# A change to a kernel

A Trainium2 kernel in raw Bass. Each change is traced through the code before it is run; then its result is given, and at the end why.

## The inputs

From the reference program:

~~~python
kernel_name = 'mk_gnn_resnorm_d1_gnn_r8_727a1e'
~~~

The reference program's inputs, by name, type and shape:

~~~text
x: float32 [12500, 128]
src: int32 [212500]
dst: int32 [212500]
edge_attr_16: float32 [212500, 16]
L0_gnn_ee_w1: float32 [16, 128]
L0_gnn_ee_b1: float32 [128]
L0_gnn_ee_g1: float32 [128]
L0_gnn_ee_bb1: float32 [128]
L0_gnn_ee_w2: float32 [128, 128]
L0_gnn_ee_b2: float32 [128]
L0_gnn_mlp_w1: float32 [128, 128]
L0_gnn_mlp_b1: float32 [128]
L0_gnn_mlp_g1: float32 [128]
L0_gnn_mlp_bb1: float32 [128]
L0_gnn_mlp_w2: float32 [128, 128]
L0_gnn_mlp_b2: float32 [128]
L0_gnn_mlp_g2: float32 [128]
L0_gnn_mlp_bb2: float32 [128]
~~~

## The kernel

This version passes the check below. Parts that the changes do not touch are left out, as marked.

~~~python
from contextlib import ExitStack
import numpy as np
import concourse.bass as bass
from concourse import mybir
F32, F32R, I32, BF16 = mybir.dt.float32, mybir.dt.float32r, mybir.dt.int32, mybir.dt.bfloat16
ALU = mybir.AluOpType
ACT = mybir.ActivationFunctionType
AX_X = mybir.AxisListType.X
P = 128
N, E, D, ED = 12500, 212500, 128, 16
EPS = 1e-5
GROUP_TILES = 8
GROUP_EDGES = GROUP_TILES * P
GROUPS = -(-E // GROUP_EDGES)
TILES = GROUPS * GROUP_TILES
WINDOW = 96
SLIM = 16
QUARTERS = 4
NEAR = 64
NARROW = 11
SPAN = 104
SPLITS = 3
BLOCKS = 100
LIST = 20
LISTS = BLOCKS // LIST
LIST_COLS = LIST * NARROW
GATHER = (6, 5, 5, 5)
STREAMS = len(GATHER)
GATHER_AT = (0, 6, 11, 16, 21)
DENSE = 11
SETS = (DENSE + 1) // 2
MATCHES = ((0, 4), (4, 8), (8, DENSE))
PACKS_AT = (0, 4, 8, 11, 14, 17, LIST)
MIXED_TILES = GATHER_AT[-1] + DENSE
# ... lines 35 to 37 left out
PAIR = 2
# ... lines 39 to 47 left out
CHUNK = 512
CHUNKS = N // CHUNK
TAIL = N - CHUNKS * CHUNK
PER = 4
MIXED = TILES // MIXED_TILES
# ... lines 53 to 55 left out
ROW_GROUPS = MIXED_TILES // GROUP_TILES
GROUP_SETS = GROUP_TILES // QUARTERS
ROW_ENDS = MIXED_TILES + ROW_GROUPS + STREAMS + 1
ALL_TILES = TILES
# ... lines 60 to 62 left out
RING = 3
# ... lines 64 to 69 left out
def wait(engine, semaphore, value):
    if isinstance(value, int) and value <= 0:
        return
    engine.wait_ge(semaphore, value)
def build(nc, a):
    with ExitStack() as ctx:
        def sb(name, shape, dt=F32):
            return ctx.enter_context(nc.sbuf_tensor(name, shape, dt))
# ... lines 78 to 82 left out
        def carve(k, cols, parts=P):
            taken[k] += cols
            assert taken[k] <= (k + 1) * STRIDE
            return flat[0:parts, taken[k] - cols:taken[k]]
# ... lines 87 to 92 left out
        gram1 = carve(0, ED)
        gram = carve(0, P)
        rowvec = carve(0, 3 * D).rearrange("p (k d) -> p k d", k=3)
        bnrow = carve(0, 5 * D).rearrange("p (k d) -> p k d", k=5)
# ... lines 97 to 103 stand in the diff
        src_low = flat[:, NT:NT + DENSE * MIXED]
        assert NT + DENSE * MIXED <= SPLIT_AT
        h_split = flat[:, SPLIT_AT:SPLIT_AT + BLOCKS * SPLITS * D // 2].bitcast(BF16)
        rows = carve(1, 4 * GROUP_TILES * D).rearrange("p (s n) -> p s n", s=4)
        onehot = carve(1, 2 * GROUP_TILES * WINDOW).rearrange("p (s t w) -> p s t w", s=2, w=WINDOW)
        stage_x = carve(1, 4 * CHUNK).rearrange("p (s n) -> p s n", s=4)
# ... lines 110 to 119 stand in the diff
        near_rows = carve(1, GATHER_AT[-1] * D).rearrange("p (t d) -> p t d", d=D)
        low_match = carve(1, 2 * DENSE * P // 2).bitcast(BF16).rearrange("p (v t n) -> p v t n", v=2, t=DENSE)
        near_onehot = carve(1, 2 * GATHER[0] * NEAR).rearrange("p (s t w) -> p s t w", s=2, w=NEAR)
        match = carve(1, DENSE * LIST_COLS // 2).bitcast(BF16).rearrange("p (t n) -> p t n", t=DENSE)
# ... lines 124 to 126 left out
        rel = sb("rel", [P, ALL_TILES])
# ... lines 128 to 130 left out
        eps = sb("eps", [P, 1])
# ... lines 132 to 143 left out
        mean_col = sb("mean_col", [ED, 1])
        cov = sb("cov", [ED, ED])
        cov1 = sb("cov1", [ED, ED])
# ... lines 147 to 153 stand in the diff
        place_col = sb("place_col_sb", [P, 2])
        wide = sb("wide", [P, 4])
        rounds_i = sb("rounds_i", [1, 1], I32)
# ... lines 157 to 163 left out
        summed = sb("summed", [P, 2, CHUNK])
        iota = summed[:, 0, 0:WINDOW]
# ... lines 166 to 168 left out
        center = sb("center_sb", [P, P])
        src_dense = spare[:, 2 * DENSE * MIXED:3 * DENSE * MIXED].bitcast(I32)
        ln_squares, ln_root, ln_rstd = (ln[:, m * 8 * PER:(m + 1) * 8 * PER].rearrange("p (s k) -> p s k", s=8) for m in range(3))
        bits_of = [spare[:, k * DENSE * MIXED:(k + 1) * DENSE * MIXED].bitcast(I32) for k in range(2)]
        counts_flat = counts_even[:].rearrange("p b w -> p (b w)")
        rests = [summed[:, 0, :], summed[:, 1, :], counts_flat[:, 0:2 * CHUNK].bitcast(F32),
                 counts_flat[:, 2 * CHUNK:4 * CHUNK].bitcast(F32)]
# ... lines 176 to 182 stand in the diff
            sem(n) for n in ("weights_in", "dst_in", "groups_in", "base_out", "base_in"))
        gram_in = [sem(f"gram_in{s}") for s in range(GRAM_SLOTS)]
        gram_done, ones_set, wide_ready, edge_made, ends, place_in, tile_in = (
            sem(n) for n in ("gram_done", "ones_set", "wide_ready", "edge_made", "ends", "place_in", "tile_in"))
        base_ready, step, pe_step, cleared = sem("base_ready"), sem("step"), sem("pe_step"), sem("cleared")
        root_ready, spread = sem("root_ready"), sem("spread")
        WEIGHTS = 16 + 7
        with nc.Block() as block:
            @block.sync
            def _(sp):
# ... lines 193 to 201 left out
                sp.dma_start(table[0:MIXED, 1, 0:MIXED_EDGES].bitcast(I32), a["dst_mixed"]).then_inc(groups_in, 16)
# ... lines 203 to 209 left out
            def _(act):
# ... lines 211 to 225 left out
                act.dma_start(base_dram[0:GROUPS].rearrange("(r j) -> r j", j=ROW_GROUPS), least[:, at:at + ROW_GROUPS]
                              ).then_inc(base_out, 16)
                at += ROW_GROUPS
                act.dma_start(base_dram[GROUPS:SPAN_AT].rearrange("(r j) -> r j", j=STREAMS), least[:, at:at + STREAMS]
                              ).then_inc(base_out, 16)
                at += STREAMS
                act.dma_start(base_dram[SPAN_AT:DENSE_AT].rearrange("(r o) -> r o", o=1), least[:, at:at + 1]
                              ).then_inc(base_out, 16)
                act.dma_start(base_dram[DENSE_AT:BASES].rearrange("(r t) -> r t", t=DENSE),
# ... lines 235 to 251 stand in the diff
                act.wait_ge(spread, 1)
                act.dma_start(tile_base, tiles_dram.rearrange("(o t) -> o t", o=1).broadcast_to([P, ALL_TILES])
                              ).then_inc(tile_in, 16)
                act.wait_ge(pe_step, 4)
                act.activation(bnrow[:, 2, :], ps[:, 7, 0:D], ACT.Sqrt, bias=eps[:]).then_inc(root_ready, 1)
            @block.gpsimd
# ... lines 258 to 264 stand in the diff
                pool.memset(ones_bf[:], 1.0).then_inc(cleared, 1)
                pool.memset(table[:, 0, 0:NT], 0.0).then_inc(cleared, 1)
                pool.wait_ge(base_ready, 2)
                pool.memset(table[:, 1, 0:NT], 0.0).then_inc(cleared, 1)
            @block.tensor
            def _(pe):
                def gram_slot(n, s, i):
                    pe.wait_ge(gram_in[s], 16 * (i + 1))
                    for b in range(GRAM_BLOCKS):
                        mm = pe.matmul(ps[:, 0, 0:P + 1], gram_rows[:, s, b, 0:P], gram_rows[:, s, b, :],
                                       start=(n == 0 and b == 0), stop=True, skip_group_check=True)
                    mm.then_inc(gram_done, 1)
                pe.wait_ge(ones_set, 1)
# ... lines 278 to 304 left out
            def _(dve):
                steps = [0]
                def link(ins):
                    steps[0] += 1
                    ins.then_inc(step, 1)
# ... lines 310 to 312 left out
                for k, (op, far) in enumerate(((ALU.min, least), (ALU.max, most))):
# ... lines 314 to 317 left out
                    dve.tensor_reduce(far[:, at:at + ROW_GROUPS],
                                      far[:, 0:MIXED_TILES].rearrange("r (j t) -> r j t", j=ROW_GROUPS), AX_X, op)
                    at += ROW_GROUPS
                    for j in range(STREAMS):
# ... lines 322 to 328 stand in the diff
                dve.wait_ge(base_ready, 2)
                dve.tensor_tensor(most[:], most[:], least[:], ALU.subtract)
                dve.tensor_copy(rel[:], dst_i).then_inc(spread, 1)
                dve.wait_ge(spread, 1)
                at = 0
                for last, width in ((GATHER_AT[-1], SLIM), (MIXED_TILES, NARROW), (MIXED_TILES + ROW_GROUPS, WINDOW),
                                    (ROW_ENDS - 1, NEAR), (ROW_ENDS, SPAN)):
                    ins = dve.tensor_scalar(most[:, at:last], most[:, at:last], float(width), None, ALU.is_ge)
                    at = last
                ins.then_inc(spread, 1)
                dve.wait_ge(cleared, 3)
                dve.wait_ge(spread, 2)
                dve.tensor_reduce(wide[0:MIXED, 0:1], most[:], AX_X, ALU.max).then_inc(spread, 1)
                dve.wait_ge(wide_ready, 1)
                dve.tensor_scalar(wide[:, 1:2], ps[:, 6, 0:1], 0.5, None, ALU.is_ge).then_inc(spread, 1)
                dve.wait_ge(spread, 4)
                dve.tensor_scalar(wide[:, 2:3], wide[:, 1:2], -1.0, 1.0, ALU.mult, ALU.add).then_inc(spread, 1)
# ... lines 346 to 356 stand in the diff
                dve.tensor_scalar(place[:], place[:], wide[:, 2:3], place_col[:, 0:1], ALU.mult, ALU.add)
                for first, last, width in ((SPAN_AT, BASES, NARROW), (GROUPS, SPAN_AT, NEAR), (0, GROUPS, SLIM)):
                    dve.tensor_scalar(base[:, first:last], base[:, first:last], wide[:, 2:3], float(width),
                                      ALU.mult, ALU.subtract)
# ... lines 361 to 374 left out
                link(dve.tensor_scalar(cov1[:], ps[0:ED, 4, 0:ED], 1.0 / E, None, ALU.mult))
                link(dve.tensor_tensor(cov[:], cov1[:], ps[0:ED, 5, 0:ED], ALU.subtract))
                dve.wait_ge(pe_step, 3)
# ... lines 378 to 383 stand in the diff
                link(dve.tensor_tensor(bnrow[:, 2, :], ps[:, 7, D:2 * D], rowvec[:, 0, :], ALU.add))
                link(dve.tensor_tensor(bnrow[:, 3, :], rowvec[:, 0, :], bnrow[:, 2, :], ALU.subtract))
                link(dve.tensor_tensor(bnrow[:, 4, :], bnrow[:, 3, :], bnrow[:, 1, :], ALU.mult))
                link(dve.tensor_tensor(ee_shift, bnrow[:, 4, :], rowvec[:, 2, :], ALU.add))
# ... lines 388 to 396 left out
        high_done, parts_done, features_done, clamped, onehot_done, sums_done, added, sums_kept, placed = (
            sem(n) for n in ("high_done", "parts_done", "features_done", "clamped", "onehot_done", "sums_done", "added",
# ... lines 399 to 401 left out
        matched, listed, list_kept, packed, splits_summed, folded, dense_added, keyed, prepared, padded_counts = (
            sem(n) for n in ("matched", "listed", "list_kept", "packed", "splits_summed", "folded", "dense_added", "keyed",
# ... lines 404 to 406 left out
        round_sems = [*ea_in, high_done, parts_done, features_done, clamped, onehot_done, sums_done, added, sums_kept, placed,
# ... lines 408 to 410 left out
        def open_round(windows):
            with nc.Block() as block:
# ... lines 413 to 417 left out
                def _(dve):
                    at = 0
                    for first, last, views, width in windows:
                        dve.tensor_scalar(base_i[:, at:at + last - first], base[0:1, first:last], float(width), float(N),
                                          ALU.add, ALU.min)
                        for view in views:
                            dve.tensor_scalar(view, view, -float(width), None, ALU.add)
                        at += last - first
# ... lines 426 to 442 stand in the diff
                b = 2 * (u % 2)
                dve.tensor_tensor(edge_rows[:, u % 2, :, 0:D],
                                  ps[:, b:b + 2, :].rearrange("p b (t d) -> p (b t) d", d=D),
                                  ee_negshift[:].unsqueeze(1).broadcast_to([P, GROUP_TILES, D]), ALU.max
                                  ).then_inc(clamped, 1)
            def add_window(g, u):
                at = dve.value_load(base_i[0:1, bass.ds(g, 1)], min_val=0, max_val=NT - WINDOW)
# ... lines 450 to 462 stand in the diff
                        make_onehot(i * BODY + u + 1, u + 1)
                        clamp(i * BODY + u + 1, u + 1)
                    place_groups(i * BODY + u, u)
# ... lines 466 to 473 stand in the diff
            with dve.Fori(1, BODIES - 1) as i:
                body(i)
            body(BODIES - 1, last=True)
            add_window(GROUPS - 1, BODY - 1)
        nc.all_engine_barrier()
        rounds = nc.values_load(rounds_i[0:1, 0:1], min_val=1, max_val=ROUNDS_ALL)
        with nc.Fori(0, rounds):
            open_round([(0, GROUPS, [rel[:, 0:TILES]], SLIM)])
            with nc.Block() as block:
# ... lines 483 to 496 left out
                def _(act):
                    def high(i, u):
                        if u % 2 == 0:
                            act.wait_ge(ea_in[u // 2], 16 * PARTS * (i + 1))
                        wait(act, parts_done, i * BODY + (u - 1))
                        act.activation(ea_high[:, u % 2, :], ea[:, u // 2, (u % 2) * GROUP_COLS:(u % 2 + 1) * GROUP_COLS],
                                       ACT.Copy, scale=low_rows[:, 0:1]).then_inc(high_done, 1)
# ... lines 504 to 511 stand in the diff
                                high(i, u + 2)
                            elif not last:
# ... lines 514 to 522 left out
                def _(pool):
                    def split(i, u):
                        wait(pool, features_done, i * BODY + (u - 1))
                        pool.wait_ge(high_done, i * BODY + u + 1)
                        pool.tensor_tensor(ea_parts[:, u % 2, :],
                                           ea[:, u // 2, (u % 2) * GROUP_COLS:(u % 2 + 1) * GROUP_COLS],
                                           ea_high[:, u % 2, :].bitcast(F32), ALU.subtract).then_inc(parts_done, 1)
# ... lines 530 to 540 left out
                def _(pe):
                    def features(g, u):
                        wait(pe, clamped, g - 1)
                        pe.wait_ge(parts_done, g + 1)
                        for pair in range(GROUP_TILES // PAIR):
                            mm = pe.matmul(ps[:, 2 * (u % 2) + pair // 2, (pair % 2) * PAIR * D:(pair % 2 + 1) * PAIR * D],
                                           ea_parts[:, u % 2, pair * P:(pair + 1) * P], ee_w1parts[:],
                                           start=True, stop=True)
                        mm.then_inc(features_done, 1)
                    def sums(g, u):
                        wait(pe, sums_kept, g - 1)
# ... lines 552 to 573 stand in the diff
                            if not (last and u == BODY - 1):
                                features(g + 1, u + 1)
                            sums(g, u)
                            if not (first and u == 0):
# ... lines 578 to 604 left out
        def over_chunks(engine, step_of, slots=2):
# ... lines 606 to 634 left out
        with nc.Block() as block:
            @block.sync
            def _(sp):
                def load(c, s, n):
                    wait(sp, h_ready, c - 3)
                    sp.dma_start(stage_x[:, s % 4, 0:n], a["x_t"][:, bass.ds(c * CHUNK, n)]).then_inc(x_in[s % 4], 16)
                def store(c, s, n):
                    sp.wait_ge(h_copied, c + 1)
                    sp.dma_start(rows_of(h_dram, c, n), staged_rows[0:n // PER, s % 4, :]).then_inc(h_out[s % 4], 16)
                sp.dma_start(wide_iota, a["iota"]).then_inc(wide_iota_in, 16)
# ... lines 645 to 648 left out
            def _(pe):
                def project(c, s, n):
                    wait(pe, h_half, c - 3)
                    pe.matmul(ps[:, s % 4, 0:n], ee_w2[:], table[:, 0, bass.ds(c * CHUNK, n)], start=True, stop=True
                              ).then_inc(projected, 1)
                def turn_h(c, s, n):
                    pe.wait_ge(h_ready, c + 1)
                    pe.wait_ge(edge_made, 2)
                    wait(pe, high_kept, c - 3)
                    wait(pe, rest_ready, c - 3)
                    turn(pe, 4 + s % 4, staged_h[:, s % 4, :], CHUNK).then_inc(turned, 1)
# ... lines 660 to 662 left out
            def _(dve):
                def combine(c, s, n):
                    dve.wait_ge(projected, c + 1)
                    wait(dve, turned, c - 3)
                    wait(dve, h_kept, c - 3)
# ... lines 668 to 677 left out
                def rest(c, s, n):
                    dve.wait_ge(high_kept, c + 1)
                    wait(dve, low_kept, c - 3)
                    dve.tensor_tensor(in_blocks(rests[s % 4]), in_blocks(ps[:, 4 + s % 4, :]), splits_of(c, 0),
                                      ALU.subtract).then_inc(rest_ready, 1)
                dve.wait_ge(edge_made, 1)
                dve.tensor_tensor(per_edge[:], ps[:, 7, 0:1], colvec[:, 0:1], ALU.add).then_inc(edge_made, 1)
                dve.tensor_tensor(rel[:], rel[:], tile_base, ALU.add).then_inc(bits, 1)
# ... lines 686 to 708 left out
            def _(act):
                def keep(c, s, n):
                    act.wait_ge(h_ready, c + 1)
                    act.copy(table[:, 0, bass.ds(c * CHUNK, n)], staged_h[:, s % 4, 0:n]).then_inc(h_kept, 1)
                def copy_rows(c, s, n):
                    act.wait_ge(turned, c + 1)
                    wait(act, h_out[s % 4], uses(c, s % 4, 4))
                    act.copy(staged_rows[:, s % 4, :], ps[:, 4 + s % 4, :]).then_inc(h_copied, 1)
                    act.copy(splits_of(c, 0), in_blocks(ps[:, 4 + s % 4, :])).then_inc(high_kept, 1)
                lagging(act, [keep, between, copy_rows], slots=8)
        LIST_BANKS, PACK_BANKS = (1, 2, 3), (5, 7)
# ... lines 720 to 726 left out
        with nc.Fori(0, rounds):
            open_round([(GROUPS, SPAN_AT, gathered_rel, NEAR),
                        (SPAN_AT, DENSE_AT, [dense_rel], NARROW)])
            with nc.Block() as block:
# ... lines 731 to 743 left out
                def _(pool):
                    def gather(g, u, v):
                        wait(pool, sums_done, g - (STREAMS - 1))
# ... lines 747 to 761 left out
                def _(pe):
                    def list_set(s, v, c, k):
                        p = c * SETS + k
                        pe.wait_ge(matched, s * MATCHED + c * len(MATCHES) + k // 2 + 1)
                        wait(pe, list_kept, bank_freed(s, p))
                        for t in set_of(k):
                            mm = pe.matmul(ps[:, LIST_BANKS[p % RING], (t % 2) * LIST_COLS:(t % 2 + 1) * LIST_COLS],
                                           low_match[:, v, t, :], match[:, t, :], start=True, stop=True)
                        mm.then_inc(listed, 1)
                    def pack(s, v, c, k):
# ... lines 772 to 776 left out
                        for b in range(PACKS_AT[k], PACKS_AT[k + 1]):
                            j = c * LIST + b
                            mm = pe.matmul(ps[:, PACK_BANKS[v], 0:SPLITS * D], counts[(v * LISTS + c) % 2][:, b, :],
# ... lines 780 to 783 left out
                    def sums(s, u):
# ... lines 785 to 788 left out
                        for t in range(GATHER[u]):
                            mm = pe.matmul(ps[:, 4 + 2 * (u % 2), 0:NEAR], near_rows[:, GATHER_AT[u] + t, :],
# ... lines 791 to 841 left out
                def _(dve):
                    def make_onehot(s, u):
                        wait(dve, sums_done, s * STREAMS + (u - 1))
                        at, tiles = tiles_at(s, u), GATHER[u]
                        dve.tensor_tensor(near_onehot[:, u % 2, 0:tiles, :],
                                          ps[:, 0, 0:NEAR].unsqueeze(1).broadcast_to([P, tiles, NEAR]),
                                          rel[:, bass.ds(at, tiles)].unsqueeze(2).broadcast_to([P, tiles, NEAR]),
                                          ALU.is_equal).then_inc(onehot_done, 1)
# ... lines 850 to 854 left out
                    def match_low(s, v, m):
                        first, last = MATCHES[m]
                        wait(dve, listed, (s - 1) * LISTED)
# ... lines 858 to 861 left out
                    def match_list(s, v, c, m):
                        first, last = MATCHES[m]
                        dve.wait_ge(keyed, s + 1)
                        wait(dve, listed, s * LISTED + (c * SETS + (last + 1) // 2 - SETS))
                        dve.tensor_tensor(match[:, first:last, :],
                                          ps[:, 0, 0:LIST_COLS].unsqueeze(1).broadcast_to([P, last - first, LIST_COLS]),
                                          keys[:, v, c, first:last].unsqueeze(2).broadcast_to([P, last - first, LIST_COLS]),
                                          ALU.is_equal).then_inc(matched, 1)
                    def add_window(s, u, denses):
# ... lines 871 to 873 left out
                        wait(dve, added, g)
                        wait(dve, dense_added, denses)
                        here = table[:, 0, bass.ds(at, NEAR)]
                        dve.tensor_tensor(here, here, ps[:, 4 + 2 * (u % 2), 0:NEAR], ALU.add).then_inc(added, 1)
                    def add_span(s, v, windows):
                        at = dve.value_load(base_i[0:1, bass.ds(s + NEAR_GROUPS, 1)], min_val=0, max_val=N)
                        dve.wait_ge(folded, s + 1)
                        dve.wait_ge(added, windows)
                        wait(dve, dense_added, s)
                        here = table[:, 0, bass.ds(at, SPAN)]
                        dve.tensor_tensor(here, here, ps[:, PACK_BANKS[v], SPLITS * D:SPLITS * D + SPAN], ALU.add
                                          ).then_inc(dense_added, 1)
                    def sum_splits(s, v):
                        wait(dve, folded, s)
# ... lines 888 to 890 left out
                        dve.tensor_reduce(quarters, ps[:, PACK_BANKS[v], 0:SPLITS * D].rearrange("p (k d) -> p d k", k=SPLITS),
                                          AX_X, ALU.add).then_inc(splits_summed, 1)
# ... lines 893 to 922 left out
                    dve.tensor_scalar(bits_of[1], src_dense, 9, None, ALU.arith_shift_right).then_inc(prepared, 1)
                    dve.wait_ge(prepared, 1)
                    dve.tensor_copy(src_low, bits_of[0]).then_inc(prepared, 1)
                    dve.tensor_scalar(key, bits_of[1], float(PER * NARROW), None, ALU.mult)
                    dve.wait_ge(prepared, 2)
                    dve.tensor_scalar(bits_of[0], src_dense, PER - 1, None, ALU.bitwise_and).then_inc(prepared, 1)
                    dve.wait_ge(prepared, 3)
                    dve.scalar_tensor_tensor(key, bits_of[0], float(NARROW), key, ALU.mult, ALU.add
                                             ).then_inc(prepared, 1)
# ... lines 932 to 934 left out
                    dve.wait_ge(prepared, 4)
                    dve.tensor_scalar(t1, dense_rel, float(NARROW), None, ALU.is_lt).then_inc(prepared, 1)
                    dve.wait_ge(prepared, 5)
                    dve.scalar_tensor_tensor(t2, dense_rel, 0.0, t1, ALU.is_ge, ALU.mult)
                    dve.scalar_tensor_tensor(key_of, dense_rel, 1.0, key_of, ALU.add, ALU.add).then_inc(prepared, 1)
                    dve.wait_ge(prepared, 6)
                    dve.tensor_tensor(key_of, key_of, t2, ALU.mult).then_inc(prepared, 1)
                    dve.wait_ge(prepared, 7)
                    dve.tensor_scalar(key_of, key_of, 1.0, None, ALU.subtract).then_inc(prepared, 1)
                    dve.wait_ge(prepared, 8)
                    for some in counts:
                        ins = dve.memset(some[:, :, DENSE * NARROW:], 0.0)
                    ins.then_inc(padded_counts, 1)
# ... lines 948 to 965 left out
        staged_out, staged_relu = rows[:, :, 0:CHUNK], rows[:, :, CHUNK:2 * CHUNK]
        for layer in range(2):
            weight, bias = (mlp_w1, 1) if layer == 0 else (mlp_w2, 4)
            source, out = (z, y1) if layer == 0 else (y1, y2)
            with nc.Block() as block:
                @block.tensor
                def _(pe, layer=layer, weight=weight, source=source):
                    def dense(c, s, n):
                        wait(pe, kept[layer][s % 2], by_parity(c - BANKS, s))
# ... lines 975 to 980 left out
                def _(act, layer=layer, bias=bias, source=source, out=out):
                    def relu(c, s, n):
                        wait(act, made[1], c - 3)
                        act.activation(staged_relu[:, s % 4, 0:n], source[:, bass.ds(c * CHUNK, n)], ACT.Relu,
                                       bias=bn_col[:, 0, 3:4], scale=bn_col[:, 0, 1:2]).then_inc(relued, 1)
                    def keep(c, s, n):
# ... lines 987 to 989 left out
                        act.activation(out[:, bass.ds(c * CHUNK, n)], ps[:, s, 0:n], ACT.Identity,
                                       bias=colvec[:, bias:bias + 1]).then_inc(kept[layer][s % 2], 2)
# ... lines 992 to 996 left out
                def _(dve, layer=layer, bias=bias, out=out):
                    def keep(c, s, n):
# ... lines 999 to 1001 left out
                        dve.tensor_scalar(out[:, bass.ds(c * CHUNK, n)], ps[:, s, 0:n],
                                          colvec[:, bias:bias + 1], None, ALU.add).then_inc(kept[layer][1], 2)
                    def measure(c, s, n):
                        dve.wait_ge(kept[layer][s % 2], by_parity(c, s))
                        dve.bn_stats(bn_parts[:, bass.ds(c, 1), :].rearrange("p o s -> p (o s)"),
                                     out[:, bass.ds(c * CHUNK, n)]).then_inc(stats[layer], 1)
# ... lines 1008 to 1010 left out
                    def link(ins):
                        k[0] += 1
                        ins.then_inc(ready[layer], 1)
# ... lines 1014 to 1024 left out
        relu2, residual, centered, squared, measured, rooted, inverted, normed = (
            sem(n) for n in ("relu2", "residual", "centered", "squared", "measured", "rooted", "inverted", "normed"))
        squares = table[:, 1, 0:4 * CHUNK].rearrange("p (s n) -> p s n", s=4)
        with nc.Block() as block:
            @block.sync
            def _(sp):
                def load(c, s, n):
                    wait(sp, residual, c - 3)
                    sp.dma_start(stage_x[:, s % 4, 0:n], a["x_t"][:, bass.ds(c * CHUNK, n)]).then_inc(xr_in[s % 4], 16)
                def store(c, s, n):
                    sp.wait_ge(normed, c + 1)
                    sp.dma_start(rows_of(a["out"], c, n), staged_out[0:n // PER, s % 4, :]).then_inc(out_done[s % 4], 16)
# ... lines 1037 to 1041 left out
            @block.gpsimd
            def _(pool):
                def add_x(c, s, n):
# ... lines 1045 to 1051 stand in the diff
            def _(pe):
# ... lines 1053 to 1060 stand in the diff
            @block.vector
            def _(dve):
                def by_row(v):
                    return v.rearrange("p (k d) -> p k d", k=PER)
                def measure(c, s, n):
                    q = n // PER
                    dve.wait_ge(squared, c + 1)
# ... lines 1068 to 1076 stand in the diff
                    dve.wait_ge(out_done[s % 4], uses(c, s % 4, 4) + 16)
                    dve.tensor_tensor(by_row(staged_out[0:q, s % 4, :]), by_row(ps[0:q, s, :]),
                                      ln_rstd[0:q, s, :].unsqueeze(2).broadcast_to([q, PER, D]), ALU.mult
# ... lines 1080 to 1082 left out
            def _(act):
                def relu(c, s, n):
                    wait(act, residual, c - 3)
                    act.activation(staged_relu[:, s % 4, 0:n], y2[:, bass.ds(c * CHUNK, n)], ACT.Relu,
                                   bias=bn_col[:, 1, 3:4], scale=bn_col[:, 1, 1:2]).then_inc(relu2, 1)
                def square(c, s, n):
                    q = n // PER
                    act.wait_ge(centered, c + 1)
# ... lines 1091 to 1100 stand in the diff
           L0_gnn_mlp_b2, L0_gnn_mlp_g2, L0_gnn_mlp_bb2):
    import concourse.bacc as bacc
    from concourse.bass_utils import run_bass_kernel_spmd
# ... lines 1104 to 1109 left out
    dst_p = np.full(padded, NO_NODE, dst.dtype)
    dst_p[:E] = dst
    dst_near = np.pad(dst, (0, padded - E), mode="edge")
# ... lines 1113 to 1119 stand in the diff
    w1bd = np.zeros((PARTS, PAIR, ED, PAIR, D), w1.dtype)
    for q in range(PAIR):
        w1bd[:, q, :, q] = w1
# ... lines 1123 to 1126 left out
    arrays = {
# ... lines 1128 to 1143 left out
        "ident": eye, "center": laid(eye - np.float32(1.0 / D)), "iota": laid(np.tile(np.arange(LIST_COLS, dtype=np.float32), (P, 1))),
# ... lines 1145 to 1154 left out
~~~

## The check

Each version is built for the chip and then run in the instruction-level simulator with its race detector on. The run must end, and the outputs must be finite and agree with the reference within bounds. A version can fail by a data race, a semaphore race, a deadlock, NaN or inf, wrong values, a read of memory that it has not written, or a refusal by the build. The simulator fills memory that was never written with NaN and refuses most reads of bytes that still belong to an earlier tile.

## Change 1, to the kernel above

~~~diff
--- before.py
+++ after.py
@@ -97,7 +97,7 @@
         block_mask = carve(0, P)
         tile_base = carve(0, ALL_TILES)
         dst_i = tile_base.bitcast(I32)
-        group_place = carve(0, GROUPS * GROUP_SETS)
+        group_place = carve(0, GROUPS)
         ones = carve(0, P)
         ee_shift = carve(0, D)
         ee_w1 = carve(0, D, ED)
@@ -110,10 +110,11 @@
         spare = stage_x.rearrange("p s n -> p (s n)")
         taken[1] = STRIDE + NT
         edge_rows = carve(1, 2 * GROUP_TILES * (D + 1)).rearrange("p (s t w) -> p s t w", s=2, w=D + 1)
-        slim_onehot = carve(1, 2 * GROUP_TILES * SLIM).rearrange("p (s t w) -> p s t w", s=2, w=SLIM)
-        tile_sums = carve(1, 2 * GROUP_SETS * D).rearrange("p (s k d) -> p s k d", s=2, d=D)
-        tile_counts = carve(1, 2 * GROUP_SETS * P // 2).bitcast(BF16).rearrange("p (s k d) -> p s k d", s=2, d=P)
-        group_placing = carve(1, 2 * GROUP_SETS * WINDOW).rearrange("p (s k w) -> p s k w", s=2, w=WINDOW)
+        slim_onehot = carve(1, 2 * GROUP_TILES * GROUP_SETS * SLIM).rearrange(
+            "p (s k q h w) -> p s k q h w", s=2, k=GROUP_SETS, h=GROUP_SETS, w=SLIM)
+        tile_sums = carve(1, 2 * D).rearrange("p (s d) -> p s d", s=2)
+        tile_counts = carve(1, 2 * P // 2).bitcast(BF16).rearrange("p (s d) -> p s d", s=2)
+        group_placing = carve(1, 2 * WINDOW).rearrange("p (s w) -> p s w", s=2)
         taken[1] = STRIDE + NT
         gram_rows = carve(1, GRAM_SLOTS * GRAM_BLOCKS * (P + 1)).rearrange("p (s b w) -> p s b w", s=GRAM_SLOTS, w=P + 1)
         taken[1] = STRIDE + NT
@@ -147,7 +148,7 @@
         prod = sb("prod", [ED, 2, D])
         least = sb("least", [MIXED, ROW_ENDS])
         most = sb("most", [MIXED, ROW_ENDS])
-        turned_ends = sb("turned_ends", [MIXED, QUARTERS, MIXED_TILES // QUARTERS])
+        turned_ends = sb("turned_ends", [MIXED, GROUP_TILES, ROW_GROUPS])
         base = sb("base", [P, BASES])
         base_i = sb("base_i", [1, max(GROUPS, DENSE_AT - GROUPS)], I32)
         place = sb("place", [P, MIXED])
@@ -176,7 +177,7 @@
         ps = ctx.enter_context(nc.psum_tensor("ps", [P, 8, 512], F32))
         base_dram = nc.dram_tensor("base_scratch", (BASES,), F32, kind="Internal").ap()
         tiles_dram = nc.dram_tensor("tiles_scratch", (MIXED * MIXED_TILES,), F32, kind="Internal").ap()
-        quarters_dram = nc.dram_tensor("quarters_scratch", (QUARTERS, GROUPS * GROUP_SETS), F32, kind="Internal").ap()
+        quarters_dram = nc.dram_tensor("quarters_scratch", (GROUP_TILES, GROUPS), F32, kind="Internal").ap()
         turned_dram = nc.dram_tensor("base_turned", (DENSE, MIXED), F32, kind="Internal").ap()
         h_dram = nc.dram_tensor("h_scratch", (N, D), F32, kind="Internal").ap()
         weights_in, dst_in, groups_in, base_out, base_in = (
@@ -235,17 +236,18 @@
                               least[:, GATHER_AT[-1]:MIXED_TILES]).then_inc(base_out, 16)
                 act.dma_start(tiles_dram.rearrange("(r t) -> r t", t=MIXED_TILES), least[:, 0:MIXED_TILES]
                               ).then_inc(base_out, 16)
-                act.dma_start(quarters_dram.rearrange("q (r i) -> r q i", r=MIXED), turned_ends[:]).then_inc(base_out, 16)
+                act.dma_start(quarters_dram.rearrange("t (r i) -> r t i", r=MIXED), turned_ends[:]).then_inc(base_out, 16)
                 for t in range(DENSE):
                     act.dma_start(turned_dram[t, :].rearrange("(r o) -> r o", o=1),
                                   least[:, GATHER_AT[-1] + t:GATHER_AT[-1] + t + 1]).then_inc(base_out, 16)
                 act.wait_ge(base_out, 16 * (6 + DENSE))
                 act.dma_start(base[:], base_dram.rearrange("(o g) -> o g", o=1).broadcast_to([P, BASES])
                               ).then_inc(base_in, 16)
-                act.wait_ge(ones_set, 3)
-                for q in range(QUARTERS):
-                    act.dma_start(group_place[32 * q:32 * q + SLIM, :],
-                                  quarters_dram[q:q + 1, :].broadcast_to([SLIM, GROUPS * GROUP_SETS])).then_inc(place_in, 16)
+                for t in range(GROUP_TILES):
+                    row = 32 * (t % QUARTERS) + SLIM * (t // QUARTERS)
+                    act.dma_start(group_place[row:row + SLIM, :], quarters_dram[t:t + 1, :].broadcast_to([SLIM, GROUPS])
+                                  ).then_inc(place_in, 16)
+                act.wait_ge(ones_set, 2)
                 for t in range(DENSE):
                     act.dma_start(place[t * NARROW:(t + 1) * NARROW, :],
                                   turned_dram[t:t + 1, :].broadcast_to([NARROW, MIXED])).then_inc(place_in, 16)
@@ -258,7 +260,6 @@
             def _(pool):
                 pool.memset(gram_rows[:, :, :, P:], 1.0).then_inc(ones_set, 1)
                 pool.memset(place[:], 0.0).then_inc(ones_set, 1)
-                pool.memset(group_place, 0.0).then_inc(ones_set, 1)
                 pool.memset(eps[:], EPS).then_inc(cleared, 1)
                 pool.memset(ones, 1.0).then_inc(cleared, 1)
                 pool.memset(wide[:], 0.0).then_inc(cleared, 1)
@@ -322,7 +323,7 @@
                         dve.tensor_reduce(far[:, at + j:at + j + 1], far[:, GATHER_AT[j]:GATHER_AT[j + 1]], AX_X, op)
                     at += STREAMS
                     if k == 0:
-                        dve.tensor_copy(turned_ends[:], far[:, 0:MIXED_TILES].rearrange("r (i q) -> r q i", q=QUARTERS))
+                        dve.tensor_copy(turned_ends[:], far[:, 0:MIXED_TILES].rearrange("r (i t) -> r t i", t=GROUP_TILES))
                     dve.tensor_reduce(far[:, at:at + 1], far[:, GATHER_AT[-1]:MIXED_TILES], AX_X, op
                                       ).then_inc(base_ready, 1)
                 dve.wait_ge(dst_in, 16)
@@ -346,11 +347,9 @@
                 dve.tensor_scalar(rounds_i[:], wide[0:1, 1:2], float(ROUNDS_ALL - 1), 1.0, ALU.mult, ALU.add)
                 dve.wait_ge(base_in, 16)
                 dve.wait_ge(spread, 5)
-                dve.wait_ge(place_in, 16 * (DENSE + QUARTERS))
+                dve.wait_ge(place_in, 16 * (DENSE + GROUP_TILES))
                 dve.wait_ge(weights_in, 16 * WEIGHTS)
-                by_group = group_place.rearrange("p (g k) -> p g k", k=GROUP_SETS)
-                dve.tensor_tensor(by_group, by_group, base[:, 0:GROUPS].unsqueeze(2).broadcast_to([P, GROUPS, GROUP_SETS]),
-                                  ALU.subtract)
+                dve.tensor_tensor(group_place, group_place, base[:, 0:GROUPS], ALU.subtract)
                 dve.tensor_tensor(place[:], place[:], base[:, SPAN_AT:DENSE_AT], ALU.subtract).then_inc(spread, 1)
                 dve.wait_ge(spread, 6)
                 dve.tensor_scalar(group_place, group_place, wide[:, 2:3], place_col[:, 1:2], ALU.mult, ALU.add)
@@ -378,6 +377,7 @@
                 link(dve.tensor_tensor(prod[:, 0, :], ps[0:ED, 6, 0:D], ee_w1, ALU.mult))
                 link(dve.tensor_scalar(prod[:, 1, :], ee_w1, mean_col[:, 0:1], None, ALU.mult))
                 dve.wait_ge(pe_step, 4)
+                dve.tensor_copy(ps[:, 7, 0:WINDOW], iota)
                 dve.wait_ge(root_ready, 1)
                 link(dve.reciprocal(bnrow[:, 0, :], bnrow[:, 2, :]))
                 link(dve.tensor_tensor(bnrow[:, 1, :], bnrow[:, 0, :], rowvec[:, 1, :], ALU.mult))
@@ -426,17 +426,18 @@
         def move_base(dve, first, last, width):
             dve.tensor_scalar(base[:, first:last], base[:, first:last], float(width), None, ALU.add)
         def sums_bank(u):
-            return ps[:, 4 + 2 * (u % 2), 0:GROUP_SETS * (D + 1)].rearrange("p (k w) -> p k w", w=D + 1)
-        def folded_at(u):
-            return ps[:, 5 + 2 * (u % 2), 0:2 * WINDOW].rearrange("p (k w) -> p k w", k=2)
+            return ps[:, 4 + 2 * (u % 2), 0:D + 1]
+        window_bank = ps[:, 5, 0:2 * WINDOW].rearrange("p (k w) -> p k w", k=2)
         def window_sums(dve):
-            nodes = iota[:, 0:SLIM]
+            nodes = ps[:, 7, 0:WINDOW]
             def make_onehot(g, u):
                 wait(dve, sums_done, g - 1)
-                dve.tensor_tensor(slim_onehot[:, u % 2],
-                                  nodes.unsqueeze(1).broadcast_to([P, GROUP_TILES, SLIM]),
-                                  rel[:, bass.ds(g * GROUP_TILES, GROUP_TILES)].unsqueeze(2)
-                                  .broadcast_to([P, GROUP_TILES, SLIM]), ALU.is_equal).then_inc(onehot_done, 1)
+                for k in range(GROUP_SETS):
+                    ins = dve.tensor_tensor(slim_onehot[:, u % 2, k, :, k, :],
+                                            nodes[:, 0:SLIM].unsqueeze(1).broadcast_to([P, QUARTERS, SLIM]),
+                                            rel[:, bass.ds(g * GROUP_TILES + k * QUARTERS, QUARTERS)].unsqueeze(2)
+                                            .broadcast_to([P, QUARTERS, SLIM]), ALU.is_equal)
+                ins.then_inc(onehot_done, 1)
             def clamp(g, u):
                 dve.wait_ge(features_done, g + 1)
                 wait(dve, sums_done, g - 1)
@@ -450,13 +451,11 @@
                 dve.wait_ge(folded, g + 1)
                 wait(dve, added, g)
                 here = table[:, 0:2, bass.ds(at, WINDOW)]
-                dve.tensor_tensor(here, here, folded_at(u), ALU.add).then_inc(added, 1)
+                dve.tensor_tensor(here, here, window_bank, ALU.add).then_inc(added, 1)
             def place_groups(g, u):
                 wait(dve, folded, g - 1)
-                dve.tensor_tensor(group_placing[:, u % 2],
-                                  iota.unsqueeze(1).broadcast_to([P, GROUP_SETS, WINDOW]),
-                                  group_place[:, bass.ds(g * GROUP_SETS, GROUP_SETS)].unsqueeze(2)
-                                  .broadcast_to([P, GROUP_SETS, WINDOW]), ALU.is_equal).then_inc(placed, 1)
+                dve.tensor_tensor(group_placing[:, u % 2], nodes, group_place[:, bass.ds(g, 1)].broadcast_to([P, WINDOW]),
+                                  ALU.is_equal).then_inc(placed, 1)
             def body(i, first=False, last=False):
                 for u in range(BODY):
                     if not (last and u == BODY - 1):
@@ -466,8 +465,7 @@
                     if not (first and u == 0):
                         add_window(i * BODY + u - 1, u - 1)
             dve.memset(edge_rows[:, :, :, D:], 1.0)
-            for u in range(2):
-                dve.memset(sums_bank(u), 0.0)
+            dve.memset(slim_onehot.rearrange("p s k q h w -> p (s k q h w)"), 0.0)
             make_onehot(0, 0)
             clamp(0, 0)
             body(0, first=True)
@@ -504,8 +502,8 @@
                     def keep_sums(g, u):
                         act.wait_ge(sums_done, g + 1)
                         wait(act, folded, g - 1)
-                        act.copy(tile_counts[:, u % 2], sums_bank(u)[:, :, D:].broadcast_to([P, GROUP_SETS, P]))
-                        act.copy(tile_sums[:, u % 2], sums_bank(u)[:, :, 0:D]).then_inc(sums_kept, 1)
+                        act.copy(tile_counts[:, u % 2], sums_bank(u)[:, D:].broadcast_to([P, P]))
+                        act.copy(tile_sums[:, u % 2], sums_bank(u)[:, 0:D]).then_inc(sums_kept, 1)
                     def body(i, last=False):
                         for u in range(BODY):
                             if u < 2:
@@ -552,22 +550,20 @@
                         pe.wait_ge(onehot_done, g + 1)
                         pe.wait_ge(clamped, g + 1)
                         for t in range(GROUP_TILES):
-                            q = t % QUARTERS
-                            mm = pe.matmul(sums_bank(u)[32 * q:32 * q + SLIM, t // QUARTERS, :], slim_onehot[:, u % 2, t, :],
-                                           edge_rows[:, u % 2, t, :], start=True, stop=True, tile_position=(0, 32 * q))
+                            k, q = t // QUARTERS, t % QUARTERS
+                            mm = pe.matmul(sums_bank(u)[32 * q:32 * (q + 1), :],
+                                           slim_onehot[:, u % 2, k, q].rearrange("p h w -> p (h w)"),
+                                           edge_rows[:, u % 2, t, :], start=(k == 0), stop=(k == GROUP_SETS - 1),
+                                           tile_position=(0, 32 * q))
                         mm.then_inc(sums_done, 1)
                     def fold_tiles(g, u):
-                        wait(pe, added, g - 1)
+                        wait(pe, added, g)
                         pe.wait_ge(sums_kept, g + 1)
                         pe.wait_ge(placed, g + 1)
-                        for k in range(GROUP_SETS):
-                            pe.matmul(folded_at(u)[:, 1, :], tile_counts[:, u % 2, k, :],
-                                      group_placing[:, u % 2, k, :].bitcast(BF16)[:, 1:2 * WINDOW:2],
-                                      start=(k == 0), stop=(k == GROUP_SETS - 1))
-                        for k in range(GROUP_SETS):
-                            mm = pe.matmul(folded_at(u)[:, 0, :], tile_sums[:, u % 2, k, :], group_placing[:, u % 2, k, :],
-                                           start=(k == 0), stop=(k == GROUP_SETS - 1))
-                        mm.then_inc(folded, 1)
+                        pe.matmul(window_bank[:, 1, :], tile_counts[:, u % 2, :],
+                                  group_placing[:, u % 2, :].bitcast(BF16)[:, 1:2 * WINDOW:2], start=True, stop=True)
+                        pe.matmul(window_bank[:, 0, :], tile_sums[:, u % 2, :], group_placing[:, u % 2, :],
+                                  start=True, stop=True).then_inc(folded, 1)
                     def body(i, first=False, last=False):
                         for u in range(BODY):
                             g = i * BODY + u
@@ -1045,7 +1041,9 @@
                     pool.wait_ge(relu2, c + 1)
                     pool.wait_ge(xr_in[s % 4], uses(c, s % 4, 4) + 16)
                     wait(pool, centered, c - 1)
-                    pool.tensor_tensor(summed[:, s % 2, 0:n], staged_relu[:, s % 4, 0:n], stage_x[:, s % 4, 0:n], ALU.add
+                    pool.tensor_tensor(summed[:, s % 2, 0:n].rearrange("p (k m) -> p m k", k=PER),
+                                       staged_relu[:, s % 4, 0:n].rearrange("p (m k) -> p m k", k=PER),
+                                       stage_x[:, s % 4, 0:n].rearrange("p (m k) -> p m k", k=PER), ALU.add
                                        ).then_inc(residual, 1)
                 over_chunks(pool, add_x, slots=BANKS)
             @block.tensor
@@ -1053,8 +1051,9 @@
                 def center_rows(c, s, n):
                     pe.wait_ge(residual, c + 1)
                     wait(pe, normed, c - (BANKS - 1))
+                    q = n // PER
                     for k in range(PER):
-                        mm = pe.matmul(ps[0:n // PER, s, k * D:(k + 1) * D], summed[:, s % 2, k:n:PER], center[:],
+                        mm = pe.matmul(ps[0:q, s, k * D:(k + 1) * D], summed[:, s % 2, k * q:(k + 1) * q], center[:],
                                        start=True, stop=True)
                     mm.then_inc(centered, 1)
                 over_chunks(pe, center_rows, slots=BANKS)
@@ -1068,9 +1067,12 @@
                     dve.tensor_reduce(ln_squares[0:q, s, :], by_row(squares[0:q, s % 4, :]), AX_X, ALU.add
                                       ).then_inc(measured, 1)
                 def invert(c, s, n):
-                    q = n // PER
+                    if n == CHUNK and s % 2 == 0:
+                        return
                     dve.wait_ge(rooted, c + 1)
-                    dve.reciprocal(ln_rstd[0:q, s, :], ln_root[0:q, s, :]).then_inc(inverted, 1)
+                    q, first = n // PER, s - s % 2
+                    dve.reciprocal(ln_rstd[0:q, first:s + 1, :], ln_root[0:q, first:s + 1, :]
+                                   ).then_inc(inverted, s + 1 - first)
                 def normalize(c, s, n):
                     q = n // PER
                     dve.wait_ge(inverted, c + 1)
@@ -1091,10 +1093,12 @@
                     wait(act, measured, c - 3)
                     act.activation(squares[0:q, s % 4, :], ps[0:q, s, :], ACT.Square).then_inc(squared, 1)
                 def root(c, s, n):
-                    q = n // PER
+                    if n == CHUNK and s % 2 == 0:
+                        return
                     act.wait_ge(measured, c + 1)
-                    act.activation(ln_root[0:q, s, :], ln_squares[0:q, s, :], ACT.Sqrt, bias=eps[0:q, :], scale=1.0 / D
-                                   ).then_inc(rooted, 1)
+                    q, first = n // PER, s - s % 2
+                    act.activation(ln_root[0:q, first:s + 1, :], ln_squares[0:q, first:s + 1, :], ACT.Sqrt,
+                                   bias=eps[0:q, :], scale=1.0 / D).then_inc(rooted, s + 1 - first)
                 lagging(act, [relu, between, between, square, between, root], BANKS)
 def kernel(x, src, dst, edge_attr_16, L0_gnn_ee_w1, L0_gnn_ee_b1, L0_gnn_ee_g1, L0_gnn_ee_bb1, L0_gnn_ee_w2,
            L0_gnn_ee_b2, L0_gnn_mlp_w1, L0_gnn_mlp_b1, L0_gnn_mlp_g1, L0_gnn_mlp_bb1, L0_gnn_mlp_w2,
@@ -1113,7 +1117,7 @@
     src_units = src_p.reshape(MIXED, MIXED_TILES, P)
     rows_of_place = np.arange(P)
     place_col = np.stack([np.where(rows_of_place < DENSE * NARROW, rows_of_place % NARROW, -N),
-                          np.where(rows_of_place % 32 < SLIM, rows_of_place % 32, -N)], axis=1).astype(np.float32)
+                          rows_of_place % SLIM], axis=1).astype(np.float32)
     edges_p = np.zeros((padded, ED), edges.dtype)
     edges_p[:E] = edges
     w1 = np.asarray(L0_gnn_ee_w1)
~~~

### Trace

1. Hunks in order.
 - `group_place` shrinks from GROUPS*GROUP_SETS to GROUPS columns in region 0.
 - `slim_onehot` becomes (s, k, q, h, w); `tile_sums`, `tile_counts` and `group_placing` lose their k dimension.
 - `turned_ends` and `quarters_dram` go from four quarters to eight tiles.
 - The act DMAs that fill `group_place` number eight, and the `ones_set` wait falls from 3 to 2 and moves after them.
 - The pool memset of `group_place` goes.
 - The `turned_ends` copy groups by t=GROUP_TILES.
 - `place_in` is awaited at DENSE + GROUP_TILES, and the subtraction becomes two-dimensional.
 - A DVE copy of `iota` into `ps[:, 7, 0:WINDOW]` is added.
 - Banks 4 and 6 hold one accumulated set each, and bank 5 becomes the only `window_bank`; one-hots, adds and placing follow.
 - The memset of the sums banks becomes a memset of `slim_onehot`.
 - `keep_sums`, `sums` and `fold_tiles` are rewritten, and the fold waits `added` at g.
 - `summed` is written permuted, and `center_rows` reads it contiguously.
 - `invert` and `root` work on pairs of slots.
 - The second column of `place_col` becomes row % SLIM.

2. Sizes. E = 212500 over 1024 gives GROUPS = 208 and TILES = 1664. MIXED_TILES = 21 + 11 = 32, ROW_GROUPS = 4, MIXED = 52. `turned_ends` is [52, 8, 4], and the source 32 columns split as i=4, t=8. `quarters_dram` (8, 208) viewed as "t (r i) -> r t i" is [52, 8, 4]. The shapes agree.

3. Does removing the memset leave unwritten rows in `group_place`? The row starts for t = 0..3 are 0, 32, 64, 96, and for t = 4..7 they are 16, 48, 80, 112, each 16 high. All 128 rows are written. `dve.wait_ge(place_in, 16 * (DENSE + GROUP_TILES))` is 16*19, and the DMAs number 8 + 11 = 19, so only full completion satisfies it. The reads of `quarters_dram` follow `act.wait_ge(base_out, 16 * (6 + DENSE))`, which still covers the store.

4. Is `ones_set` still sufficient? The two memsets left are `gram_rows` and `place`. The `group_place` DMAs need neither. The `place` DMAs still sit after `act.wait_ge(ones_set, 2)`, the whole count. That closes it.

5. The added copy. The printed DVE lines are `dve.wait_ge(pe_step, 4)`, then `dve.tensor_copy(ps[:, 7, 0:WINDOW], iota)`, then `dve.wait_ge(root_ready, 1)`. The act side reads `act.wait_ge(pe_step, 4)`, then `act.activation(bnrow[:, 2, :], ps[:, 7, 0:D], ACT.Sqrt, bias=eps[:]).then_inc(root_ready, 1)`. Question: what orders the ScalarE read of columns 0..127 of bank 7 before the VectorE write of columns 0..95?

6. Both engines are released by the same `pe_step` value of 4. The semaphore that says the Sqrt is finished is `root_ready`, and DVE waits for it only after issuing the copy. Nothing on the act side waits for the copy, which increments no semaphore at all. No earlier DVE wait can imply the Sqrt: its only printed completion signal is `root_ready`, first awaited one line too late. The pair is therefore unordered in both directions, on the same bytes.

7. What the chip does with the pair: the Trainium skill's PSUM page says two engines touching the same bank and quadrant at once raise a collision, whichever columns they use, and that the hardware does not arbitrate. Here the columns overlap too, so an early copy would also make the first 96 columns of the Sqrt take the square root of iota plus EPS, and `bnrow` would be wrong. The hazard does not need a loop; it occurs once in the setup.

8. Could the copy be harmless for the later reader `ps[:, 7, D:2 * D]`? Those are columns 128..255, so that read is not overwritten. It concerns a different range and does not order the Sqrt.

9. `sums`: for k=0 the four matmuls start their four column quadrants, and for k=1 each adds. The zero region is bank by quadrant, so the q's do not clear each other. The stationary operand is [P, 32], whose half h != k stays zero from `dve.memset(slim_onehot...)`. Output rows 32q..32q+31 are all written, so the removed bank memset is not needed for `keep_sums`.

10. Does a single `window_bank` deadlock or get overwritten? `fold_tiles` g waits `added` at g, meaning add_window(g-1) is done. On DVE, for group g the order is the one-hot and clamp of g+1, place_groups(g), then add_window(g-1), which needs `folded` at g, given by fold g-1. For g=0 `wait` returns on 0; for g=1, fold 1 needs `added` 1, from add_window(0) after `folded` 1; the last, 207, needs 207. There is no cycle, and the bank is free before each fold.

11. Two matmuls with start=True share bank 5 at disjoint columns. The second clears the bits but not the first's data, and neither accumulates afterwards. Values stand.

12. `summed` permuted: element (k, m) holds column m*4+k, and `center_rows` takes k*q..(k+1)*q, the former `k:n:PER`. For the tail n = 212, q = 53. Equivalent.

13. Pairs: for c=0, s=0 returns; at c=1 both slots are done with an increment of 2, so `rooted` and `inverted` reach 2. The tail is c=24, s=0, first=0, one slot, count 25. Whether normalize(c) for even c runs on DVE after invert(c+1) depends on lag lists that are left out, so it is not judged.

14. Ranking: the bank 7 pair in steps 5 to 7 stands in the setup, before any round, and holds on every schedule as an unordered overlap. The pair processing in step 13 is later and only unknown. The forecast is a data race between the DVE copy into bank 7 and the act Sqrt read.

Verdict before the run: it fails with a data race (chance of passing: 4 in 100).

### Result

The version failed with a data race.

~~~text
PsumBankConflict: PSUM bank conflict (core 0): Activation READ(ps) and the earlier DVE WRITE(ps) both use PSUM bank 7, partitions 0-31, and nothing orders them: the earlier instruction is DVE instruction #45 and engine Activation is only synchronized with DVE instructions through #44.
Prior Instruction I-389 : DVE TensorCopy wait:S[pe_step]>=4 out=[dt.float32@ps_set+3584:[[4096, 128], [1, 96]]] in=[dt.float32@summed_set:[[1024, 128], [1, 96]]] 
Current Instruction I-177 : ACT Activation wait:S[pe_step]>=4 out=[dt.float32@table_set+17233:[[40640, 128], [1, 128]]] in=[dt.float32@ps_set+3584:[[4096, 128], [1, 128]], dt.float32@eps_set:[[1, 128], [1, 1]], 1, 0] func=ActivationFunctionType.Sqrt  update:S[root_ready]++1
~~~

## Trying a fix

Steps 5 to 7 found this fault: the message's DVE TensorCopy I-389, DVE instruction #45, and ACT Sqrt I-177 share bank 7 with only `pe_step` at 4 before both. The copy must follow `dve.wait_ge(root_ready, 1)`, a wait that already stands on the next line.

~~~diff
--- before.py
+++ after.py
@@ -378,6 +378,6 @@
                 link(dve.tensor_scalar(prod[:, 1, :], ee_w1, mean_col[:, 0:1], None, ALU.mult))
                 dve.wait_ge(pe_step, 4)
+                dve.wait_ge(root_ready, 1)
                 dve.tensor_copy(ps[:, 7, 0:WINDOW], iota)
-                dve.wait_ge(root_ready, 1)
                 link(dve.reciprocal(bnrow[:, 0, :], bnrow[:, 2, :]))
                 link(dve.tensor_tensor(bnrow[:, 1, :], bnrow[:, 0, :], rowvec[:, 1, :], ALU.mult))
~~~

`root_ready` is raised by the Sqrt itself, so its read of bank 7 is finished when the copy starts. The swap adds no wait, count or space, and the rounds read the iota only in a later block. Remaining risks are faults that the first one hid: the lag between `normalize` and the paired `invert`, whose lists are left out, and the `slim_onehot` memset overwritten by `make_onehot` on the same engine. Both seem less likely than a pass. Chance of passing: 85 in 100.

The patched version failed with a data race.

~~~text
RaceCondition: Single-core race (core 0)
WRITE(table) without proper synchronization with prior op WRITE(table) which is DVE instruction #61, but this WRITE is only synchronized with DVE instructions through #58.
Prior Instruction I-1022 : DVE Memset out=[dt.float32@table_set+34992:[[40640, 128], [1, 512]]] mode=Const constant=0 
Current Instruction I-1023 : DVE TensorTensor out=[dt.float32@table_set+34992:[[40640, 128], [32, 4], [1, 16]]] in=[dt.float32@ps_set+3584:[[4096, 128], [0, 4], [1, 16]], dt.float32@rel_set:[[1664, 128], [1, 4], [0, 16]]] op=AluOpType.is_equal 
~~~

### A second try, on top of the first

The first fault is gone: the Sqrt and copy conflict is no longer reported, and a second fault that it hid now shows. I-1022, DVE instruction #61, is the memset of all 512 columns of `slim_onehot`. I-1023 is the first `is_equal` of `make_onehot(0, 0)`, in its 4 blocks of 16 columns at step 32. It starts at the same offset 34992, while DVE is synchronized with itself only through #58. The memset carries no increment, so nothing orders the two writes. Change 1 set this off by adding the whole-tensor memset. `make_onehot` writes only the halves whose h index equals k, so only the halves with h = 1 - k need zeros. Clearing just those halves removes the overlap without a new semaphore. The `edge_rows` memset at `D:` and `clamp` at `0:D` are split the same way.

~~~diff
--- before.py
+++ after.py
@@ -466,5 +466,6 @@
                         add_window(i * BODY + u - 1, u - 1)
             dve.memset(edge_rows[:, :, :, D:], 1.0)
-            dve.memset(slim_onehot.rearrange("p s k q h w -> p (s k q h w)"), 0.0)
+            for k in range(GROUP_SETS):
+                dve.memset(slim_onehot[:, :, k, :, 1 - k, :], 0.0)
             make_onehot(0, 0)
             clamp(0, 0)
~~~

With GROUP_SETS = 2, the two memsets write 256 of the 512 columns and the one-hots write the other 256, in both slots, so no DVE write meets another unordered one there. PE waits for `onehot_done`, raised by a later DVE instruction, as it already relies on for the `edge_rows` memset. The new risk is the four-dimensional memset pattern, which matches the `edge_rows` form. The paired `invert` against the left-out lag lists remains the main unknown. Chance of passing: 80 in 100.

The patched version passed the check.

The run confirms both edits together in the simulator (not run on a chip). They cure both faults. The copy now follows the Sqrt's own signal and gives up only its freedom to overlap the Sqrt, which was the fault. The split memsets add no wait and keep the needed zeros, 256 of 512 columns. An increment on the whole memset, awaited by DVE before `make_onehot(0, 0)`, would be another mend. The paired `invert` passed too.

## Why change 1 failed

The deciding rule for the first fault is in the Trainium skill's PSUM page: two engines must not touch one bank and quadrant unordered, and the hardware does not arbitrate. The kernel before the change had no copy into PSUM at that point; its one-hots read `iota` from SBUF.

The second fault rests on a rule of the check: issue order on VectorE does not order two writes of the same bytes, so the later write must follow a wait that covers the earlier one or an explicit drain. Before the change no printed line cleared `slim_onehot`: each one-hot wrote all the columns that its matmul read, and the memset cleared the sums banks instead.

A chip could be harmed by the first fault: an early copy would feed iota to the Sqrt (not run).

The trace in hindsight. Steps 5 to 7 decided the first failure, and the first message confirms their pair, bank and operation. Recounts agree: 208 groups, 52 rows, 8 + 11 = 19 placing DMAs, and a tail of 212 columns with q = 53.

The trace missed a second fault. Step 9 relied on the zeros of the `slim_onehot` memset without asking what orders it before `make_onehot(0, 0)`, which writes a quarter of the same columns. The run of the first try shows that this alone also fails the check. Its forecast had named that pair as a risk but judged it less likely than a pass.

Step 13 left a doubt that rests on left-out lines: the slot s=0 for c=24 needs the value of `BANKS`, which is not printed, and the lag lists are not all shown. The patched version keeps the pairing and passed, which settles that doubt for the simulator.

To carry over. When an access to a PSUM bank is added on one engine, list the reads and writes that other engines make in the same bank and quadrant, and check that a wait on completion orders each of them before or after it, as the values require. Here the wait on the Sqrt had to stand before the copy. A wait shared by both engines orders nothing between them. When a memset is added to supply zeros, check also what orders it before the next write of the same bytes, even on the same engine, or clear only the bytes that the later writes leave alone.
